# A change to a kernel

A Trainium2 kernel in raw Bass. Each change is traced through the code before it is run; then its result is given, and at the end why.

## The inputs

From the reference program:

~~~python
kernel_name = 'mk_xattn_seq_d4_seqx_r8_4fb54e'
~~~

The reference program's inputs, by name, type and shape:

~~~text
x: float32 [16, 128, 256]
ctx_2048: float32 [16, 128, 256]
mask_BxS2_ik0: int32 [16, 128]
mask_1x1xSxS2_fc1: float32 [1, 1, 128, 128]
mask_Bx1xSxS2_ff1: float32 [16, 1, 128, 128]
L0_xattn_Wq: float32 [16, 128]
L0_xattn_bq: float32 [16]
L0_xattn_Wk: float32 [16, 128]
L0_xattn_bk: float32 [16]
L0_xattn_Wv: float32 [128, 128]
L0_xattn_bv: float32 [128]
L1_xattn_q_w: float32 [256, 256]
L1_xattn_q_b: float32 [256]
L1_xattn_kv_w: float32 [256, 512]
L1_xattn_kv_b: float32 [512]
L1_xattn_out_w: float32 [256, 256]
L1_xattn_out_b: float32 [256]
L1_xattn_postnorm_w: float32 [256]
L1_xattn_mlp_w1: float32 [256, 1024]
L1_xattn_mlp_b1: float32 [1024]
L1_xattn_mlp_w2: float32 [1024, 256]
L1_xattn_mlp_b2: float32 [256]
L2_xattn_ln1_scale: float32 [256]
L2_xattn_ln1_offset: float32 [256]
L2_xattn_wq1: float32 [256, 2048]
L2_xattn_bq1: float32 [2048]
L2_xattn_wk1: float32 [256, 2048]
L2_xattn_bk1: float32 [2048]
L2_xattn_wv1: float32 [256, 2048]
L2_xattn_bv1: float32 [2048]
L2_xattn_wo1: float32 [2048, 256]
L2_xattn_bo1: float32 [256]
L2_xattn_bias_k1: float32 [1, 1, 16, 128]
L2_xattn_bias_v1: float32 [1, 1, 16, 128]
L2_xattn_ln2_scale: float32 [256]
L2_xattn_ln2_offset: float32 [256]
L2_xattn_wq2: float32 [256, 2048]
L2_xattn_bq2: float32 [2048]
L2_xattn_wk2: float32 [256, 2048]
L2_xattn_bk2: float32 [2048]
L2_xattn_wv2: float32 [256, 2048]
L2_xattn_bv2: float32 [2048]
L2_xattn_wo2: float32 [2048, 256]
L2_xattn_bo2: float32 [256]
L2_xattn_bias_k2: float32 [1, 1, 16, 128]
L2_xattn_bias_v2: float32 [1, 1, 16, 128]
L2_xattn_ln_mlp_scale: float32 [256]
L2_xattn_ln_mlp_offset: float32 [256]
L2_xattn_w_fc1: float32 [256, 1024]
L2_xattn_b_fc1: float32 [1024]
L2_xattn_w_fc2: float32 [1024, 256]
L2_xattn_b_fc2: float32 [256]
L3_xattn_ln1_s: float32 [256]
L3_xattn_ln1_b: float32 [256]
L3_xattn_w_qkv: float32 [256, 768]
L3_xattn_b_qkv: float32 [768]
L3_xattn_w_ao: float32 [256, 256]
L3_xattn_b_ao: float32 [256]
L3_xattn_ln2_s: float32 [256]
L3_xattn_ln2_b: float32 [256]
L3_xattn_w_q: float32 [256, 256]
L3_xattn_b_q: float32 [256]
L3_xattn_w_kv: float32 [256, 512]
L3_xattn_b_kv: float32 [512]
L3_xattn_w_co: float32 [256, 256]
L3_xattn_b_co: float32 [256]
L3_xattn_ln3_s: float32 [256]
L3_xattn_ln3_b: float32 [256]
L3_xattn_w1: float32 [256, 1024]
L3_xattn_b1: float32 [1024]
L3_xattn_w2: float32 [1024, 256]
L3_xattn_b2: float32 [256]
~~~

## The kernel

This version passes the check below. Parts that the changes do not touch are left out, as marked.

~~~python
from contextlib import ExitStack
import concourse.bass as bass
from concourse import mybir
F32 = mybir.dt.float32
F32R = mybir.dt.float32r
I32 = mybir.dt.int32
ALU = mybir.AluOpType
ACT = mybir.ActivationFunctionType
AX = mybir.AxisListType
P = 128
B, S, D = 16, 128, 256
DC = D // P
GB = 4
G = B // GB
T = GB * S
# ... lines 16 to 18 left out
QH = 4
H2, K2 = 16, 128
HG = 4
# ... lines 22 to 28 stand in the diff
L3_MLP3_SLACK, L3_MLP3_RATE = 4, 2.3
COLUMNS = {"L1_xattn_q_b": 2, "L1_kv_b_k": 2, "L1_kv_b_v": 2, "L1_xattn_postnorm_w": 2, "L1_xattn_mlp_b1": 8}
for _i in "12":
# ... lines 32 to 37 left out
class Slot:
    def __init__(self, t, full=None, empty=None):
        self.t, self.full, self.empty, self.after = t, full, empty, None
        self.taken, self.uses, self.fills, self.freed = False, 0, 0, None
class Use:
    def __init__(self, slot):
        self.slot, self.t, self.n, self.before, self.after = slot, slot.t, slot.uses, slot.freed, slot.after
class Ring:
    def __init__(self, slots):
        self.slots, self.n = list(slots), 0
    def full(self):
        return all(s.taken for s in self.slots)
    def spare(self):
        return not self.full()
    def take(self):
        assert not self.full(), "the ring is too short"
        while self.slots[self.n % len(self.slots)].taken:
            self.n += 1
        slot = self.slots[self.n % len(self.slots)]
        self.n += 1
        use = Use(slot)
        slot.taken, slot.uses = True, slot.uses + 1
        return use
# ... lines 61 to 69 left out
def run(stages):
    while True:
        try:
            next(stages)
        except StopIteration as end:
            return end.value
# ... lines 76 to 85 left out
        self.order, self.place, self.counts, self.sems, self.use, self.info = [], {}, {}, {}, {}, {}
    def emit(self, stage, *key, **info):
        n = self.counts.get(stage, 0)
        self.counts[stage] = n + 1
        assert (stage, *key) not in self.place, (stage, key)
        self.place[(stage, *key)] = n + 1
        self.order.append((stage, key))
        self.info[(stage, *key)] = info
    def sem(self, name):
        if name not in self.sems:
            self.sems[name] = self.ctx.enter_context(self.nc.semaphore(name.replace(".", "_").replace(":", "_")))
        return self.sems[name]
    def done(self, name, *key):
        stage = name.split(".")[1].split(":")[0]
        return self.sem(name), self.place[(stage, *key)]
    def event(self, ev):
        if ev is None:
            return None, 0
        if ev[0] == "full":
            u = self.use[ev[1:]]
            return u.slot.full, u.fill
        if ev[0] == "empty":
            u = self.use[ev[1:]]
            return u.slot.empty, u.n + 1
        if ev[0] == "dma":
            return self.sem(ev[1]), ev[2]
        return self.done(*ev)
# ... lines 113 to 117 left out
    def slot(self, ring, *key):
        self.use[key] = ring.take()
    def free(self, *key, by=None):
        slot = self.use[key].slot
        slot.taken, slot.freed = False, by
# ... lines 123 to 131 left out
    def wait_ge(self, sem, value):
        if value > 0 and self.made.get(sem.name, 0) < value:
            self.eng.wait_ge(sem, value)
            self.made[sem.name] = value
def f32(ap):
    return ap.bitcast(F32)
def matmul_split(e, out, st, mv, start, stop, check=True):
# ... lines 139 to 142 left out
PHASES = ("l0", "l1", "l2a", "l3")
class Kernel:
    def __init__(self, nc, ctx, a, out):
        self.nc, self.ctx, self.a, self.out = nc, ctx, a, out
# ... lines 147 to 153 stand in the diff
        return Ring([Slot(self.sb(f"{name}{i}", shape, dt, scope)) for i in range(n)])
    def banks(self, *ids):
        return Ring([self.bank_slots[i] for i in ids])
    def cols(self, name):
        at = 0
        for n, c in COLUMNS.items():
            if n == name:
                return self.columns[:, at:at + c]
            at += c
        raise KeyError(name)
# ... lines 164 to 166 left out
    def load_weight(self, name, src, engine, view=None):
        pl, w = self.pl, self.wts[name]
# ... lines 169 to 182 left out
    def norm(self, u, g, src, src_done, gain, shift, rms, eps, dst, after=None, split=True):
        pl = self.pl
        yield from pl.until(self.xn)
        pl.slot(self.xn, "xn", u)
        self.norms[u] = dict(split=split, g=g, src=src, src_done=src_done, gain=gain, shift=shift, rms=rms, eps=eps, dst=dst, st=self.st,
                             xn_stage=self.xn_stage, last=self.last_norm.get(id(self.st)))
        self.last_norm[id(self.st)] = u
        for half in range(2):
            pl.emit("norm_stats", u, half)
            yield
        pl.emit("norm_var", u)
        yield
        yield from self.pause()
        pl.emit("norm_rstd", u)
        yield
        yield from self.pause()
        stage = self.norms[u]["xn_stage"]
        yield
        yield from self.pause()
        for half in range(2):
            pl.emit(stage.split(".")[1], u, half)
            yield
        if after is not None:
            after()
        if split:
            yield from pl.until(self.ntmp)
            pl.slot(self.ntmp, "ntmp", u)
        yield
        yield from self.pause()
# ... lines 212 to 218 stand in the diff
                pl.emit("norm_split", u, c)
        pl.free("xn", u, by=("full", "norm_tr", u, DC - 1))
        if not split:
            yield from self.pause()
            return ("empty", "norm_tr", u, DC - 1)
        pl.free("ntmp", u, by=("dve.norm_split", u, DC - 1))
        yield
# ... lines 226 to 241 stand in the diff
            yield
    def bias_rows(self, key, g, bias, *events):
        self.pl.emit("x_bias", key, g=g, bias=bias, events=events)
# ... lines 245 to 250 left out
        return ("empty", kind, src, 1)
    def project_cols(self, p, w, off, src, src_done, bias, dst, dst_key):
        pl = self.pl
# ... lines 254 to 260 stand in the diff
    def project_rows(self, p, w, off, src, src_done, dst_key):
        pl = self.pl
        for h in range(2):
# ... lines 264 to 272 left out
        return dict(st=self.sb(name + "_st", [P, GB, 6], F32, scope), mv=self.sb(name + "_mv", [P, GB, 2], F32, scope),
                    rs=self.sb(name + "_rs", [P, 5, GB], F32, scope))
    def plan(self):
        nc, a, pl = self.nc, self.a, self.pl
# ... lines 277 to 287 left out
        self.bank_slots = [Slot(t, pl.sem(f"pe.bank_full:{i}"), pl.sem(f"any.bank_empty:{i}")) for i, t in enumerate(tiles)]
        self.four_slot = Slot(self.ps_four, pl.sem("pe.four_full"), pl.sem("any.four_empty"))
        self.high_slot = Slot(self.ps_high, pl.sem("pe.high_full"), pl.sem("any.high_empty"))
        pl.emit("const")
        for phase in (self.plan_l0_l1, self.plan_l2_attention, self.plan_l3):
            with ExitStack() as scope:
                phase(scope)
        for g in range(G):
            pl.emit("store", g, after=self.x_done[g])
    def plan_l0_l1(self, scope):
        pl, a = self.pl, self.a
# ... lines 299 to 310 stand in the diff
        with ExitStack() as raw_scope:
            for n, k, m in (("w2", FC, D), ("w1", DC, F)):
                self.mlp_raw["l1", n] = self.sb("l1_raw_" + n, [P, k, m], F32, raw_scope)
# ... lines 314 to 317 left out
        self.wts["l1_wq"] = dict(t=sb("l1_wq", [P, 2, DC, D], F32R))
# ... lines 319 to 324 left out
        self.barrier("l1")
        self.plan_l1(scope)
    def plan_l0(self, scope):
        pl, a = self.pl, self.a
# ... lines 329 to 333 left out
        scores, tr, acc, misc = self.banks(0, 1), self.banks(2, 3), self.banks(4, 5), self.banks(6, 7)
# ... lines 335 to 395 left out
    def plan_l1(self, scope):
        pl = self.pl
        self.phase, self.xn_stage = "l1", "act.norm_xa"
# ... lines 399 to 405 stand in the diff
        vv = [self.ring(f"l1_vv{i}", 1, [P, GB, 2, D], F32, scope) for i in range(2)]
        mask_i, keys = self.ring("l1_mask_i", 1, [P, GB, S], I32, scope), self.ring("l1_keys", 2, [P, GB, S], F32R, scope)
        self.mt, self.vv = [x.t for x in mt.slots], [x.slots[0].t for x in vv]
        four, high = Ring([self.four_slot]), Ring([self.high_slot])
        low = self.bank_slots[0:4]
        over = self.tr = self.misc = self.side = self.banks(0, 1, 2, 3)
        bk1, pw, b1 = (self.cols(n) for n in ("L1_kv_b_k", "L1_xattn_postnorm_w", "L1_xattn_mlp_b1"))
# ... lines 413 to 417 left out
        begun, ready, h_done = {}, {}, {}
        def begin(g):
            t = ("l1", g)
            yield from pl.until(xs)
            pl.slot(xs, "xs", t)
# ... lines 423 to 429 stand in the diff
            yield from pl.until(keys)
            pl.slot(mask_i, "mask_i", g)
            pl.slot(keys, "keys", g)
            pl.emit("l1_mask_load", g)
            yield from pl.until(kT)
            pl.slot(kT, "kT", t)
            for i, (src, done) in enumerate(((("ctx", g), None), (("xs", t), xs_done))):
                k_done = yield from self.project_cols(("l1_k", g, i), "l1_wk", 0, src, done, bk1, i, ("kT", t))
            yield from pl.until(qT)
            pl.slot(qT, "qT", t)
            q_done = yield from self.project_cols(("l1_q", g), "l1_wq", 0, ("xs", t), xs_done, self.cols("L1_xattn_q_b"),
                                                  None, ("qT", t))
            pl.emit("l1_key_mask", g)
            pl.free("mask_i", g, by=("dve.l1_key_mask", g))
            begun[g] = dict(xs_done=xs_done, q_done=q_done, k_done=k_done)
            yield
        def values(g):
            t = ("l1", g)
            for i, (src, done) in enumerate(((("ctx", g), None), (("xs", t), begun[g]["xs_done"]))):
                yield from pl.until(vv[i])
# ... lines 450 to 460 left out
        def heads(n):
            g = n // GB
            pl.slot(qp, "qp", n)
            pl.slot(kp, "kp", n)
            pl.emit("l1_heads", n, **begun[g])
            if n % GB == GB - 1:
                pl.free("qT", ("l1", g), by=("pool.l1_heads", n))
        def maxima(n, j):
            g = n // GB
            if j == 0:
                pl.slot(mt, "mt", n)
            pl.bank((four, high)[j], "four", n, "max", j)
# ... lines 473 to 478 stand in the diff
                pl.free("kT", ("l1", g), by=("full", "four", n, "max", 1))
                pl.free("keys", g, by=("full", "four", n, "max", 1))
# ... lines 481 to 512 left out
        def end(g):
# ... lines 514 to 519 left out
            for h in range(2):
                yield from pl.until(self.side)
                pl.bank(self.side, "out32", t, h)
                pl.emit("out32", t, h, w=self.l1_out_w, over=("pool.l1_ao", g * GB + GB - 1))
                pl.free("out32", t, h)
# ... lines 525 to 541 stand in the diff
                                            for g in range(1, G)))
        due = 0.0
        def fill(n):
# ... lines 545 to 551 left out
        for n in range(B + 1):
# ... lines 553 to 559 left out
            fill(n)
            if n < B:
                maxima(n, 1)
# ... lines 563 to 568 stand in the diff
                over_v(n - 1, 0)
                over_v(n - 1, 1)
# ... lines 571 to 596 stand in the diff
        for i, (n, k, m) in enumerate((("w2", FC, D), ("w1", DC, F))):
            self.mlp_w[phase, n] = self.sb(f"{phase}_{n}", [P, 2, k, m], F32R, scope), before[2 + i]
    def mlp_weights(self, phase, landed, parts=(("w1", 0), ("w2", 0), ("w1", 1), ("w2", 1))):
# ... lines 600 to 602 left out
    def mlp_input(self, u, m, hs_done):
        pl = self.pl
        yield from pl.until(self.mhs)
        pl.slot(self.mhs, "mhs", m)
        for c in range(DC):
# ... lines 608 to 616 stand in the diff
                pl.bank(self.misc, "up3", m, k)
                pl.emit("up3", m, k)
            if k == FC - 1:
                pl.free("mhs", m, by=("full", "up3", m, k))
            if k == 2:
                for i in range(2):
                    yield from pl.until(self.side)
                    pl.bank(self.side, "side", m, i)
            if k >= 2:
                pl.emit("down3", m, k - 2)
                pl.free("hid3", m, k - 2, by=("pe.down3", m, k - 2))
                yield
            if k < FC:
                pl.slot(self.hid3, "hid3", m, k)
# ... lines 631 to 638 stand in the diff
        sb = lambda n, s, dt=F32: self.sb(n, s, dt, scope)
        shapes = {**{k: [P, 2, DC, HG * K2] for k in ("wq", "wk", "wv")}, "wo": [P, 2, HG, D]}
        second = {k: Slot(sb(f"l2_{k}1", s, F32R)) for k, s in shapes.items()}
# ... lines 642 to 652 left out
        self.xn = self.ntmp = self.staging = staging
        V = self.ring("l2_V", 2, [P, GB, HG * K2], F32, scope)
# ... lines 655 to 657 left out
        self.st = self.norm_tiles("l2a", scope)
        self.tr, acc, proj, score_ring = self.banks(2, 3), self.banks(4, 5), self.banks(6, 7), self.banks(0, 1)
# ... lines 660 to 662 left out
        wslots, h_done = {}, {}
# ... lines 664 to 789 left out
        self.xn = self.ntmp = Ring([Slot(spare.t[:, 2 * i:2 * i + 2, :].rearrange("p b n -> p (b n)")) for i in range(2)])
        for k in shapes:
            W[k].slots[0].freed = ("dve.mlp_w", "l1", "w2", 1)
        self.slack = L2_SLACK
# ... lines 794 to 797 left out
        self.slack = 0
        self.xn = self.ntmp = staging
        spare.freed = ("dve.norm_split", ("l2a", 0, 2), DC - 1)
        for slot in (*second.values(), *late):
# ... lines 802 to 823 left out
        pl, a = self.pl, self.a
        self.phase, self.xn_stage = "l3", "act.norm_xa"
        sb = lambda n, s, dt=F32: self.sb(n, s, dt, scope)
        cols = {n: self.cols("L3_xattn_" + n)
                for n in ("ln1_s", "ln1_b", "ln2_s", "ln2_b", "ln3_s", "ln3_b", "b_qkv", "b_q", "b_kv", "b1")}
# ... lines 829 to 836 left out
        self.work = self.xn = self.staging = self.ring("l3_work", 2, [P, GB * D], F32, scope)
# ... lines 838 to 840 left out
        self.st = self.norm_tiles("l3", scope)
        hsr = self.ring("l3_hs", 2, [P, DC * T], F32, scope)
        qp, kT = self.ring("l3_qp", 2, [P, DC, 2, GB, S], F32, scope), self.ring("l3_kT", 2, [P, DC, GB, 1, S], F32, scope)
# ... lines 844 to 847 left out
        four, over = Ring([self.four_slot]), self.banks(4, 5, 6, 7)
        self.tr = self.misc = self.side = self.banks(*range(8))
        begun, ready, h_done = {}, {}, {}
# ... lines 851 to 1009 left out
        sm, pt = self.ring("l3_sm", 2, [P, 16, S], F32, attention), self.ring("l3_pt", 2, [P, 4, 4 * S], F32, attention)
        MS = self.ring("l3_mask2_", 2, [P, 2, GB, S], F32, attention)
        for slot in (*sm.slots, *pt.slots, *MS.slots):
            slot.freed = last
        self.xn_stage = "act.norm_xa"
        pl.emit("four_taken", "l3", emptied=[(slot.empty, slot.uses) for slot in self.bank_slots[0:4]])
        self.tr = self.misc = self.side = over
        self.slack = L3_SLACK
# ... lines 1018 to 1051 left out
        self.xn_stage = "dve.norm_xn"
        pl.emit("four_given", "l3", emptied=[(self.four_slot.empty, self.four_slot.uses)])
        self.tr = self.misc = self.side = self.banks(*range(8))
        self.slack = L3_MLP3_SLACK
# ... lines 1056 to 1064 left out
        nm = self.norms[u]
# ... lines 1066 to 1075 left out
    def sync_program(self, e):
        pl, a, q = self.pl, self.a, Queue(e)
        sem, use = pl.sem, pl.use
# ... lines 1079 to 1120 left out
        def l2_w_load(k, at, hg):
            u, n = use["l2_staging", k, at, hg], str(at + 1)
            q.wait_ge(*pl.event(u.before))
            if k == "wo":
                src = a["L2_xattn_wo" + n][hg * HG * K2:(hg + 1) * HG * K2, :].rearrange("(c p) n -> p c n", p=P)
                dst = u.t[:].rearrange("p (c n) -> p c n", c=HG)
            else:
                src = a[f"L2_xattn_{k}{n}"].rearrange("(c p) n -> p c n", p=P)[:, :, hg * HG * K2:(hg + 1) * HG * K2]
                dst = u.t[:].rearrange("p (c n) -> p c n", c=DC)
# ... lines 1130 to 1153 left out
        stages = dict(const=const, l0_loads=l0_loads, l1_loads=l1_loads, load_group=load_group, w_kv_load=w_kv_load,
# ... lines 1155 to 1157 left out
                      phase=lambda name: self.phase_start(q, e, name))
# ... lines 1159 to 1161 left out
        q.wait_ge(sem("sp.store"), 16 * G)
        e.nop()
    def gpsimd_program(self, e):
        pl, q = self.pl, Queue(e)
        sem, use = pl.sem, pl.use
# ... lines 1167 to 1185 left out
            for t in (*self.mt, *self.vv):
                e.memset(t[:], 0.0).then_inc(sem("pool.l1_const"), 1)
        def l1_heads(n):
            f, b, t = pl.info["l1_heads", n], n % GB, ("l1", n // GB)
            qp, kp, qT, kT = use["qp", n], use["kp", n], use["qT", t].t, use["kT", t].t
            q.wait_ge(sem("dve.const"), 2)
            q.wait_ge(*pl.event(f["q_done"]))
            q.wait_ge(*pl.event(f["k_done"]))
            q.wait_ge(*pl.event(qp.before))
            for i in range(2):
                e.tensor_scalar(qp.t[:, :, i, :], qT[:, :, b, :], self.parity[:, i:i + 1], 0.0, ALU.mult, ALU.add)
            q.wait_ge(*pl.event(kp.before))
            for i in range(2):
                ins = e.tensor_scalar(kp.t[:, :, i, :].rearrange("p j (s t) -> p j s t", s=2), kT[:, :, b],
                                      self.parity[:, i:i + 1], self.spare_row[:, i:i + 1], ALU.mult, ALU.add)
            ins.then_inc(sem("pool.l1_heads"), 1)
        def l0_scores(b):
            pr, mx = use["prob", b].t, use["mx", b].t
            q.wait_ge(*pl.done("dve.l0_scores:r", b))
            e.tensor_tensor(pr[:], pr[:], mx[:, 2, :].unsqueeze(2).to_broadcast([P, 2, D]), ALU.mult).then_inc(
                sem("pool.l0_scores"), 1)
        def w_pool(name, c0):
            f = pl.info["w_pool", name, c0]
            t = self.wts[name]["t"]
            st = use["staging", name, c0].t[:, 0:f["m"] * f["n"]].rearrange("p (c n) -> p c n", c=f["m"])
            hi, lo = (t[:, s, c0:c0 + f["m"], :] for s in (0, 1))
            q.wait_ge(*pl.event(f["landed"]))
            e.tensor_scalar(hi, st, 1.0, 1.0, ALU.mult, ALU.mult).then_inc(sem("pool.w_pool:hi"), 1)
            q.wait_ge(*pl.done("pool.w_pool:hi", name, c0))
            e.tensor_tensor(lo, st, f32(hi), ALU.subtract).then_inc(sem("pool.w_pool"), 1)
        def w_kv(i):
            st = use["staging", "l1_wkv"].t[:].rearrange("p (c n s) -> p c n s", c=DC, s=2)[:, :, :, i]
            hi, lo = self.wkv[:, i, 0], self.wkv[:, i, 1]
            q.wait_ge(*pl.event(pl.info["w_kv_load",]["landed"]))
            e.tensor_scalar(hi, st, 1.0, 1.0, ALU.mult, ALU.mult).then_inc(sem("pool.w_kv:hi"), 1)
            q.wait_ge(*pl.done("pool.w_kv:hi", i))
            e.tensor_tensor(lo, st, f32(hi), ALU.subtract).then_inc(sem("pool.w_kv"), 1)
        def l2_w(k, at, hg, half):
# ... lines 1224 to 1226 left out
            st = u[:].rearrange("p (c n) -> p c n", c=c)[:, cs]
# ... lines 1228 to 1233 left out
        def norm_rstd(u):
            nm = self.norms[u]
# ... lines 1236 to 1254 left out
            e.tensor_tensor(x, x, f["bias"][:].unsqueeze(1).to_broadcast([P, GB, D]), ALU.add).then_inc(sem("pool.x_bias"), 1)
# ... lines 1256 to 1285 left out
        def l1_y0(g):
            ys, u = use["ys", g].t[:].rearrange("p (b d) -> p b d", b=GB), use["ys", g]
# ... lines 1288 to 1307 left out
        def l3_mask2(g):
            ms = use["mask2", g].t
            q.wait_ge(*pl.event(pl.info["l3_mask2_load", g]["landed"]))
            e.tensor_scalar(ms[:, 1], ms[:, 0], -1.0, 40000.0, ALU.add, ALU.mult).then_inc(sem("pool.l3_mask2"), 1)
        stages = dict(const=const, l0_scores=l0_scores, w_pool=w_pool, w_kv=w_kv, l2_w=l2_w, x_bias=x_bias, norm_rstd=norm_rstd, l3_const=l3_const, l3_scores=l3_scores, l1_ao=l1_ao, l3_ao=l3_ao, l1_const=l1_const,
                      l1_heads=l1_heads, l1_y0=l1_y0, l2_k=l2_k, l2_norm=l2_norm, l3_mask2=l3_mask2,
                      phase=lambda name: self.phase_start(q, e, name))
# ... lines 1315 to 1317 left out
    def scalar_program(self, e):
        pl, q = self.pl, Queue(e)
        sem, use = pl.sem, pl.use
# ... lines 1321 to 1323 left out
        def l0_project(b):
# ... lines 1325 to 1328 left out
            e.activation(qk.t[:, 1, :], bk.t[0:D0, D:2 * D], ACT.Identity, bias=self.bk0[:, 0:1]).then_inc(bk.slot.empty, 1)
# ... lines 1330 to 1332 left out
            q.wait_ge(*pl.done("dve.l0_project:v", b))
            e.activation(self.ctxT[:, 0, :, h], bv.t[:, 2 * P:4 * P].rearrange("p (c n) -> p c n", c=2), ACT.Copy).then_inc(
                sem("act.l0_project"), 1)
        def l0_scores(b):
            bk, pr, mx = use["l0_scores", b], use["prob", b], use["mx", b].t
            q.wait_ge(*pl.done("dve.l0_scores:m", b))
            q.wait_ge(*pl.event(pr.before))
            table(ACT.Exp)
            for c in range(2):
                ins = e.activation(pr.t[:, c, :], bk.t[:, c * D:(c + 1) * D], ACT.Exp, bias=mx[:, 0, c:c + 1],
# ... lines 1343 to 1348 stand in the diff
            e.activation(xs.t[:, 0, c, :], bk.t, ACT.Copy).then_inc(sem("act.l1_xT"), 1)
        def table(func):
            if func in (ACT.Exp, ACT.Ln) and self.table_set != "natural_log_exp_and_others":
# ... lines 1352 to 1355 left out
        def norm_xa(u, half):
            nm = self.norms[u]
            rs, xn = nm["st"]["rs"], use["xn", u]
            if half == 0:
                q.wait_ge(*pl.done("pool.norm_rstd", u))
                q.wait_ge(*pl.event(xn.before))
            for b in (2 * half, 2 * half + 1):
                ins = e.activation(xn.t[:].rearrange("p (b d) -> p b d", b=GB)[:, b, :], self.rows_of(u, b), ACT.Identity,
# ... lines 1364 to 1369 stand in the diff
            q.wait_ge(*pl.event(tmp.before))
            e.activation(tmp.t[:].rearrange("p (c t) -> p c t", c=DC)[:, c, :], bk.t, ACT.Identity,
                         scale=nm["gain"][:, c:c + 1], bias=nm["shift"][:, c:c + 1] if nm["shift"] is not None else 0.0
# ... lines 1373 to 1378 stand in the diff
            q.wait_ge(*pl.event(dst.before))
            e.activation(out, bk.t.rearrange("p (b t) -> p b t", b=GB), ACT.Identity, bias=f["bias"][:, j:j + 1]).then_inc(
                bk.slot.empty, 1)
        def l1_probs(n, s):
            bk, pt = use["four", n, "prob", s], use["pt", n, s]
            q.wait_ge(*pl.event(("full", "four", n, "prob", s)))
            q.wait_ge(*pl.event(pt.before))
# ... lines 1386 to 1391 left out
        def hid3(m, k):
# ... lines 1393 to 1397 left out
            e.activation(bk.t, bk.t, f["func"], bias=f["b1"][:, k:k + 1]).then_inc(sem("act.hid3"), 1)
        def l3_keys(kind, g, j):
            f, bk = pl.info["l3_keys", kind, g, j], use["cols", (kind, g, "keys"), j]
            dst = use[f["dst"]]
            q.wait_ge(*pl.event(("full", "cols", (kind, g, "keys"), j)))
            q.wait_ge(*pl.event(dst.before))
            e.activation(dst.t[:, j, :, 0, :], bk.t.rearrange("p (b t) -> p b t", b=GB), ACT.Identity,
                         bias=self.l3_cols["b_qkv"][:, 2 + j:3 + j]).then_inc(bk.slot.empty, 1)
        def l3_queries(kind, g, j):
            f, bk = pl.info["l3_queries", kind, g, j], use["cols", (kind, g, "queries"), j]
            dst = use[f["dst"]]
            q.wait_ge(sem("dve.l3_const:q"), 2)
            q.wait_ge(*pl.event(("full", "cols", (kind, g, "queries"), j)))
            q.wait_ge(*pl.event(dst.before))
# ... lines 1412 to 1415 left out
        def l3_probs(n):
            bk, pt = use["four", "l3", n, 1], use["pt", n]
# ... lines 1418 to 1493 left out
    def vector_program(self, e):
        pl, q = self.pl, Queue(e)
        sem, use = pl.sem, pl.use
# ... lines 1497 to 1548 left out
        def l0_loads():
            q.wait_ge(sem("sp.l0_small"), 96)
            e.tensor_scalar(self.ones[:], self.wvT[:], 0.0, 1.0, ALU.mult, ALU.add).then_inc(sem("dve.l0_loads"), 1)
        def l0_project(b):
# ... lines 1553 to 1556 left out
            e.tensor_copy(v.t[:].rearrange("p c n -> p (c n)"), bv.t[:, 0:2 * P]).then_inc(sem("dve.l0_project:v"), 1)
            hi, lo = self.ctxT[:, 0, :, h], self.ctxT[:, 1, :, h]
            q.wait_ge(*pl.done("act.l0_project", b))
            e.tensor_tensor(lo, bv.t[:, 2 * P:4 * P].rearrange("p (c n) -> p c n", c=2), f32(hi), ALU.subtract).then_inc(
                bv.slot.empty, 1)
        def l0_scores(b):
            bk, mx = use["l0_scores", b], use["mx", b]
            q.wait_ge(*pl.event(("full", "l0_scores", b)))
            q.wait_ge(*pl.event(mx.before))
            e.tensor_reduce(mx.t[:, 0, :], bk.t.rearrange("p (c n) -> p c n", c=2), AX.X, ALU.max, negate=True).then_inc(
                sem("dve.l0_scores:m"), 1)
            q.wait_ge(*pl.event(("empty", "l0_scores", b)))
            e.reciprocal(mx.t[:, 2, :], mx.t[:, 1, :]).then_inc(sem("dve.l0_scores:r"), 1)
        def l0_values(b):
            bk, pt = use["l0_tr", b], use["probT", b]
            q.wait_ge(*pl.event(("full", "l0_tr", b)))
            q.wait_ge(*pl.event(pt.before))
            e.tensor_copy(pt.t[:].rearrange("p m n -> p (m n)"), bk.t).then_inc(bk.slot.empty, 1)
        def l0_out(b):
            bk, x = use["l0_out", b], self.x_tok[:, b, :]
            q.wait_ge(*pl.event(("full", "l0_out", b)))
            e.scalar_tensor_tensor(out=x, in0=bk.t[:, 0:D], scalar=self.bv0[:, 0:1], in1=x, op0=ALU.add,
                                   op1=ALU.add).then_inc(bk.slot.empty, 1)
        def w_dve(name, c0):
            f = pl.info["w_dve", name, c0]
            t = self.wts[name]["t"]
            st = use["staging", name, c0].t[:, 0:f["m"] * f["n"]].rearrange("p (c n) -> p c n", c=f["m"])
            hi, lo = (t[:, s, c0:c0 + f["m"], :] for s in (0, 1))
            q.wait_ge(*pl.event(f["landed"]))
            e.tensor_copy(hi, st).then_inc(sem("dve.w_dve:hi"), 1)
# ... lines 1587 to 1595 stand in the diff
            q.wait_ge(*pl.event(ky.before))
            e.tensor_scalar(ky.t[:], mi[:], 0.0, NEG, ALU.is_equal, ALU.mult).then_inc(sem("dve.l1_key_mask"), 1)
        def out32(t, h):
# ... lines 1599 to 1603 left out
            q.wait_ge(*pl.event(("full", "out32", t, h)))
            e.tensor_tensor(y, y, bk.t.rearrange("p (b d) -> p b d", b=2), ALU.add).then_inc(bk.slot.empty, 1)
        def norm_stats(u, half):
            nm = self.norms[u]
            st = nm["st"]["st"]
            q.wait_ge(*pl.event(nm["src_done"]))
            if nm["src"] is not None:
                q.wait_ge(*pl.event(("empty", "out32", u, 0)))
# ... lines 1612 to 1614 left out
        def norm_var(u):
            nm = self.norms[u]
            st, mv, rs = (nm["st"][k] for k in ("st", "mv", "rs"))
# ... lines 1618 to 1621 left out
            if not nm["rms"]:
                self.rms += 1
                q.wait_ge(sem("dve.norm_rms"), self.rms)
                if nm["last"] is not None:
                    q.wait_ge(*pl.done("pool.norm_rstd", nm["last"]))
                if nm["xn_stage"] == "act.norm_xa":
                    e.tensor_scalar(rs[:, 1, :], mv[:, :, 0], -1.0, None, ALU.mult)
                e.tensor_scalar(rs[:, 3, :], mv[:, :, 1], nm["eps"], None, ALU.add).then_inc(sem("dve.norm_var"), 1)
# ... lines 1630 to 1639 left out
        def norm_xn(u, half):
            nm = self.norms[u]
            mv, rs = nm["st"]["mv"], nm["st"]["rs"]
            xn = use["xn", u]
# ... lines 1644 to 1646 left out
            for b in (2 * half, 2 * half + 1):
                dst = xn.t[:].rearrange("p (b d) -> p b d", b=GB)[:, b, :]
# ... lines 1649 to 1653 left out
        def norm_split(u, c):
            nm = self.norms[u]
            tmp = use["ntmp", u].t[:].rearrange("p (c t) -> p c t", c=DC)[:, c, :]
            dst = use[nm["dst"]]
# ... lines 1658 to 1768 left out
        def l2_tr(n):
            bk, pt = use["l2_tr", n], use["l2_probT", n]
            q.wait_ge(*pl.event(("full", "l2_tr", n)))
            q.wait_ge(*pl.event(pt.before))
            e.tensor_copy(pt.t[:], bk.t).then_inc(bk.slot.empty, 1)
        def l2_values(n):
# ... lines 1775 to 1777 left out
            e.scalar_tensor_tensor(out=ao[:, 1, :], in0=bk.t, scalar=self.cols(f"L2_xattn_bv{at + 1}")[:, hd:hd + 1],
                                   in1=f32(ao[:, 0, :]), op0=ALU.add, op1=ALU.subtract).then_inc(bk.slot.empty, 1)
        def l2_bw(at, hg):
            bk, n = use["l2_bw", at, hg], str(at + 1)
            if hg == 0:
                q.wait_ge(sem("sp.columns"), 16)
                e.tensor_tensor(self.dv[:], self.cols("L2_xattn_bias_v" + n), self.cols("L2_xattn_bv" + n),
                                ALU.subtract).then_inc(sem("dve.l2_bw:d"), 1)
                if at:
                    q.wait_ge(*pl.event(("full", "l2_bw", at - 1, H2 // HG - 1)))
                    q.wait_ge(*pl.done("pe.l2_out_bias", at - 1, G - 1))
                else:
                    e.tensor_scalar(self.dsel[:].rearrange("p i a c -> p i (a c)"), self.ident[:, 0:1].unsqueeze(2).to_broadcast(
                        [P, 2, H2 * H2]), 0.0, None, ALU.mult).then_inc(sem("dve.l2_bw:z"), 1)
# ... lines 1792 to 1796 left out
                e.tensor_tensor(lo, self.dv[:], f32(hi), ALU.subtract).then_inc(sem("dve.l2_bw:s"), 1)
            q.wait_ge(*pl.event(("full", "l2_bw", at, hg)))
            if hg == 0:
                e.tensor_copy(self.BW[:], bk.t[0:H2, 0:D]).then_inc(bk.slot.empty, 1)
            else:
                q.wait_ge(*pl.event(("empty", "l2_bw", at, hg - 1)))
# ... lines 1803 to 1809 stand in the diff
                      l2_v=l2_v, l2_scores=l2_scores, l2_norm=l2_norm, l2_tr=l2_tr,
                      l2_values=l2_values, l2_bw=l2_bw, phase=lambda name: self.phase_start(q, e, name))
        for stage, key in pl.order:
            if stage in stages:
                stages[stage](*key)
    def tensor_program(self, e):
        pl, q = self.pl, Queue(e)
        sem, use = pl.sem, pl.use
# ... lines 1818 to 1831 left out
        def l0_project(b):
# ... lines 1833 to 1846 left out
        def l0_scores(b):
# ... lines 1848 to 1853 left out
        def l0_values(b):
# ... lines 1855 to 1861 left out
        def l0_out(b):
            v, pt = use["v", b].t, use["probT", b].t
# ... lines 1864 to 1869 left out
        def l1_xT(g, c):
# ... lines 1871 to 1914 left out
        def l1_probs(n, s):
            kp, qa = use["kp", n].t, use["qa", n].t
# ... lines 1917 to 1924 left out
        def l1_over(n, j):
            f, b, t = pl.info["l1_over", n, j], n % GB, ("l1", n // GB)
            pt, vv = [use["pt", n, s].t for s in range(2)], [use["vv", t, s].t for s in range(2)]
            q.wait_ge(*pl.event(f["v_done"]))
            for s in range(2):
                q.wait_ge(*pl.event(("empty", "four", n, "prob", s)))
# ... lines 1931 to 1947 left out
        def out32(t, h):
            f, ao = pl.info["out32", t, h], use["ao", t].t
            wo = f["w"]
            q.wait_ge(*pl.event(f["over"]))
# ... lines 1952 to 1955 left out
                    ins = e.matmul(bk.t[:, b * D:(b + 1) * D], ao[:, j, 2 * h + b, :], wo[:, j, :], start=j == 0, stop=j == DC - 1)
            ins.then_inc(bk.slot.full, 1)
        def up3(m, k):
# ... lines 1959 to 1965 stand in the diff
                                   c == 0, c == DC - 1)
            ins.then_inc(bk.slot.full, 1)
        def down3(m, k):
            f, hid = self.mlps[m], [use["hid3", m, k].t[:, i, :] for i in range(2)]
            w = self.mlp_halves(f["phase"], "w2")
            q.wait_ge(*pl.done("dve.mlp_w", f["phase"], "w2", 2 * k // FC))
            q.wait_ge(*pl.event(("empty", "up3", m, k)))
            banks = [fill("side", m, i) for i in range(2)]
# ... lines 1974 to 1976 left out
            ins.then_inc(sem("pe.down3"), 1)
        def norm_tr(u, c):
            xn = use["xn", u].t[:].rearrange("p (b d) -> p b d", b=GB)
            q.wait_ge(*pl.done(self.norms[u]["xn_stage"], u, 1))
            bk = fill("norm_tr", u, c)
            for b in range(GB):
                ins = e.transpose(bk.t[:, b * S:(b + 1) * S], xn[:, b, c * P:(c + 1) * P], self.ident[:])
            ins.then_inc(bk.slot.full, 1)
        def cols(p, j):
            f = pl.info["cols", p, j]
            w, src = self.wts[f["w"]], self.halves(f["src"])
            q.wait_ge(*pl.event(w["done"]))
            q.wait_ge(*pl.event(f["src_done"]))
            bk = fill("cols", p, j)
            for c in range(DC):
                ins = matmul_split(e, bk.t, [w["t"][:, s, c, f["off"] + j * P:f["off"] + (j + 1) * P] for s in (0, 1)],
                                   [src[:, s, c, :] for s in (0, 1)], c == 0, c == DC - 1)
            ins.then_inc(bk.slot.full, 1)
        def rows(p, h, stage="rows"):
# ... lines 1996 to 1998 left out
            q.wait_ge(*pl.event(f["src_done"]))
# ... lines 2000 to 2013 left out
        def plain_cols(f, key):
            hs = use[f["hs"]].t[:].rearrange("p (c t) -> p c t", c=DC)
# ... lines 2016 to 2210 left out
~~~

## The check

Each version is built for the chip and then run in the instruction-level simulator with its race detector on. The run must end, and the outputs must be finite and agree with the reference within bounds. A version can fail by a data race, a semaphore race, a deadlock, NaN or inf, wrong values, a read of memory that it has not written, or a refusal by the build. The simulator fills memory that was never written with NaN and refuses most reads of bytes that still belong to an earlier tile. The race detector takes semaphore waits and drains, with what follows from them, as order. Queue order serves between TensorE's matmuls and transposes, except in the row-tile case below; on another engine it does not order a compute instruction's write after an earlier compute instruction's read, whatever the distance. It also counts as data races, when nothing orders them, two engines on one PSUM bank and 32-partition quadrant, reads included; two matmuls from different row tiles of one tiling mode into one bank and quadrant; and two Pool instructions in which different Q7 cores both read or both write the same 16 partitions, the cores being counted from each operand's start partition. A wait on an engine's compute instruction covers its earlier compute instructions. Most reads of SBUF or PSUM bytes last written under another tensor's name are refused, padding included.

## Change 1, to the kernel above

~~~diff
--- before.py
+++ after.py
@@ -22,7 +22,7 @@
 F = 1024
 FC = F // P
 NEG = -1.0e30
-L1_RATE, L1_SLACK = (0.7, 1.0, 1.0, 0.9), 1
+L1_RATE, L1_SLACK = (0.7, 0.85, 0.85, 0.85), 1
 L2_SLACK = 2
 L3_RATE, L3_SLACK = 2.1, 2
 L3_MLP2_SLACK, L3_MLP2_RATES = 12, (5.0, 9.5, 9.5)
@@ -147,7 +147,7 @@
         self.pl = Plan(nc, ctx)
         self.norms, self.mlps, self.outs, self.nas, self.wts = {}, {}, {}, {}, {}
         self.x_done, self.dma_n = [None] * G, {}
-        self.last_norm, self.slack, self.mlp_w, self.mlp_raw = {}, 0, {}, {}
+        self.last_norm, self.slack, self.evac, self.mlp_w, self.mlp_raw = {}, 0, "act", {}, {}
     def sb(self, name, shape, dt=F32, scope=None):
         return (scope or self.ctx).enter_context(self.nc.sbuf_tensor(name, shape, dt))
     def ring(self, name, n, shape, dt=F32, scope=None):
@@ -212,7 +212,7 @@
         for c in range(DC):
             yield from pl.until(self.tr)
             pl.bank(self.tr, "norm_tr", u, c)
-            pl.emit("norm_tr", u, c)
+            pl.emit("norm_tr", u, c, by=self.evac)
             pl.free("norm_tr", u, c)
             yield
             if split:
@@ -226,16 +226,16 @@
         return ("dve.norm_split", u, DC - 1)
     def within(self, stages, tr, work, st, xn_stage):
         while True:
-            here = self.tr, self.misc, self.side, self.work, self.xn, self.st, self.xn_stage
+            here = self.tr, self.misc, self.side, self.work, self.xn, self.ntmp, self.st, self.xn_stage
             self.tr = self.misc = self.side = tr
-            self.work = self.xn = work
+            self.work = self.xn = self.ntmp = work
             self.st, self.xn_stage = st, xn_stage
             try:
                 next(stages)
             except StopIteration:
                 return
             finally:
-                self.tr, self.misc, self.side, self.work, self.xn, self.st, self.xn_stage = here
+                self.tr, self.misc, self.side, self.work, self.xn, self.ntmp, self.st, self.xn_stage = here
             yield
     def pause(self):
         for _ in range(self.slack):
@@ -254,7 +254,7 @@
         for j in range(DC):
             yield from pl.until(self.misc)
             pl.bank(self.misc, "cols", p, j)
-            pl.emit("cols", p, j, w=w, off=off, src=src, src_done=src_done, bias=bias, dst=dst, dst_key=dst_key)
+            pl.emit("cols", p, j, w=w, off=off, src=src, src_done=src_done, bias=bias, dst=dst, dst_key=dst_key, by=self.evac)
             pl.free("cols", p, j)
             yield
         return ("empty", "cols", p, DC - 1)
@@ -299,12 +299,14 @@
         self.phase = "l01"
         sb = lambda n, s, dt=F32: self.sb(n, s, dt, scope)
         with ExitStack() as mlp_scope:
-            self.mlp_tiles("l1", mlp_scope, (("pool.l1_heads", B - 1), ("full", "four", B - 1, "prob", 1), ("full", "over", B - 1),
+            last_hs = Slot(self.sb("l1_hs3", [P, 2, DC, T], F32R, mlp_scope))
+            last_hs.freed = ("pool.l1_heads", B - 1)
+            self.mlp_tiles("l1", mlp_scope, (None, ("full", "four", B - 1, "prob", 1), ("full", "over", B - 1),
                                              ("full", "four", B - 1, "max", 1)))
         ring = lambda n, k, s: self.ring("l1_" + n, k, s, F32, scope)
-        self.l1_buf = dict(qT=ring("qT", 2, [P, DC, GB, S]), kp=ring("kp", 2, [P, DC, 2, 2 * S]), pt=ring("pt", 2, [P, 4, 4 * S]),
-                           kT=ring("kT", 2, [P, DC, GB, 2, S]), work=ring("work", 2, [P, GB * D]), hs=ring("hs", 4, [P, DC * T]))
-        self.l1_buf["hs"].slots.reverse()
+        self.l1_buf = dict(qT=ring("qT", 2, [P, DC, GB, S]), kp=ring("kp", 2, [P, DC, 2, 2 * S]), pt=ring("pt", 2, [P, 4, 4 * S]), kT=ring("kT", 2, [P, DC, GB, 2, S]),
+                           work=ring("work", 2, [P, GB * D]))
+        self.l1_buf["hs"] = Ring([*self.ring("l1_hs", 3, [P, 2, DC, T], F32R, scope).slots[::-1], last_hs])
         self.l1_st = self.norm_tiles("l1", scope)
         self.l1_ob, self.l1_b2, self.l1_out_w = sb("l1_ob", [P, D]), sb("l1_b2", [P, D]), sb("l1_out_w", [P, DC, D])
         self.l1_buf["ao"] = ring("ao", 2, [P, DC, GB, S])
@@ -399,7 +401,7 @@
         sb = lambda n, s, dt=F32: self.sb(n, s, dt, scope)
         self.st, self.slack = self.l1_st, L1_SLACK
         xs, qT, kT, kp, pt, hs, ao = (self.l1_buf[k] for k in ("xs", "qT", "kT", "kp", "pt", "hs", "ao"))
-        self.work = self.xn = self.l1_buf["work"]
+        self.work = self.xn = self.ntmp = self.l1_buf["work"]
         qp = self.ring("l1_qp", 2, [P, DC, 2, S], F32, scope)
         mt, qa = self.ring("l1_mt", 2, [P, 4 * S], F32, scope), self.ring("l1_qa", 2, [P, 4, S], F32, scope)
         rec = self.ring("l1_rec", 2, [P, 2 * S], F32, scope)
@@ -423,7 +425,7 @@
             for c in range(DC):
                 yield from pl.until(self.tr)
                 pl.bank(self.tr, "l1_xT", g, c)
-                pl.emit("l1_xT", g, c, x_done=self.x_done[g])
+                pl.emit("l1_xT", g, c, x_done=self.x_done[g], by=self.evac)
                 pl.free("l1_xT", g, c)
                 yield
             xs_done = ("empty", "l1_xT", g, DC - 1)
@@ -473,6 +475,7 @@
             pl.emit("l1_max", n, j, emptied=[(slot.empty, slot.uses) for slot in low] if j == 0 else ())
             pl.free("four", n, "max", j)
             if j == 0:
+                over.n = 0
                 for i, slot in enumerate(low):
                     slot.after = (pl.sem("dve.l1_max:a"), n + 1) if i < 2 else (self.four_slot.empty, self.four_slot.uses)
             if j == 1 and n % GB == GB - 1:
@@ -525,17 +528,16 @@
                 yield
             pl.free("ao", t, by=("full", "out32", t, 1))
             yield from pl.until(hs)
-            pl.slot(hs, "hs", t)
+            pl.slot(hs, "mhs", t)
             def rows_done():
                 pl.free("ys", g, by=(self.norms[t]["xn_stage"], t, 1))
                 self.bias_rows(t, g, self.l1_b2, ("pool.l1_y0", g), ("full", "l1_xT", g, DC - 1))
-            h_done[g] = yield from self.norm(t, g, ("ys", g), ("empty", "out32", t, 1), pw, None, True, 1e-6, ("hs", t), rows_done,
-                                             split=False)
-        def mlp_in(g):
-            return self.mlp_input(("hs", ("l1", g)), ("l1", g), h_done[g])
+            h_done[g] = yield from self.norm(t, g, ("ys", g), ("empty", "out32", t, 1), pw, None, True, 1e-6, ("mhs", t), rows_done)
         def mlp(g):
             t = ("l1", g)
-            yield from self.mlp_split(t, "l1", b1, ACT.Gelu_apprx_tanh, (lambda: mlp_in(g + 1)) if g + 1 < G else None)
+            while g not in h_done:
+                yield
+            yield from self.mlp_split(t, "l1", b1, ACT.Gelu_apprx_tanh, h_done[g])
             self.x_done[g] = self.x_add(t, g, t, ("pool.x_bias", t))
         run(begin(0))
         rest = chain(values(0), begin(1), *(alternate(chain(values(g), begin(g + 1) if g + 1 < G else iter(())), end(g - 1))
@@ -563,6 +565,8 @@
             else:
                 next(weights)
                 next(weights)
+            if n + 1 < B and (n + 1) // GB in begun:
+                heads(n + 1)
             if n > 0:
                 while (n - 1) // GB not in ready:
                     next(rest)
@@ -571,26 +575,27 @@
             fill(n)
             if n < B:
                 run(shifted(n))
-            if n + 1 < B:
+            if n + 1 < B and ("l1_heads", n + 1) not in pl.place:
                 while (n + 1) // GB not in begun:
                     next(rest)
                 heads(n + 1)
             fill(n)
             if n < B:
                 probs(n, 0)
+            self.evac = "dve"
             fill(n)
+            self.evac = "act"
         run(rest)
         for slot in self.bank_slots[4:8]:
             slot.after = (self.high_slot.empty, self.high_slot.uses)
-        run(mlp_in(0))
-        self.l1_mlps = [self.within(mlp(g), self.banks(0, 1, 4, 5), self.work, self.st, "dve.norm_xn") for g in range(G)]
+        self.l1_mlps = [self.within(mlp(g), self.banks(0, 1, 3, 4, 5, 6), self.work, self.st, "dve.norm_xn") for g in range(G)]
         self.l1_last = self.within(chain(weights, last), self.banks(2, 3, 6, 7), self.work, self.st, "dve.norm_xn")
         while ("out32", ("l1", G - 1), 1) not in pl.place:
             next(self.l1_mlps[0])
             next(self.l1_last)
         self.barrier("l2a")
     def mlp_tiles(self, phase, scope, before):
-        self.mhs = self.ring(phase + "_mhs", 1, [P, 2, DC, T], F32R, scope)
+        self.mhs = self.ring(phase + "_mhs", 0 if phase == "l1" else 1, [P, 2, DC, T], F32R, scope)
         self.hid3 = self.ring(phase + "_hid", 2, [P, 2, T], F32R, scope)
         for slot in (*self.mhs.slots, *self.hid3.slots):
             slot.freed = before[0 if slot in self.mhs.slots else 1]
@@ -608,9 +613,9 @@
             pl.emit("mhs", m, c, src=u, src_done=hs_done)
             yield
         pl.free(*u, by=("dve.mhs", m, DC - 1))
-    def mlp_split(self, m, phase, b1, func, beside=None):
+    def mlp_split(self, m, phase, b1, func, in_done=None):
         pl = self.pl
-        self.mlps[m] = dict(phase=phase, b1=b1, func=func, down="pe.down3")
+        self.mlps[m] = dict(phase=phase, b1=b1, func=func, down="pe.down3", in_done=in_done or ("dve.mhs", m, DC - 1))
         for k in range(FC + 2):
             if k < FC:
                 yield from pl.until(self.misc)
@@ -631,8 +636,6 @@
                 pl.emit("hid3", m, k)
                 pl.free("up3", m, k)
                 yield
-            if k == FC and beside is not None:
-                yield from beside()
     def plan_l2_attention(self, scope):
         pl, a = self.pl, self.a
         self.phase, self.xn_stage = "l2a", "dve.norm_xn"
@@ -1343,6 +1346,8 @@
                                    accum_out=mx[:, 1, c:c + 1])
             ins.then_inc(bk.slot.empty, 1)
         def l1_xT(g, c):
+            if pl.info["l1_xT", g, c]["by"] != "act":
+                return
             bk, xs = use["l1_xT", g, c], use["xs", ("l1", g)]
             q.wait_ge(*pl.event(("full", "l1_xT", g, c)))
             q.wait_ge(*pl.event(xs.before))
@@ -1364,6 +1369,8 @@
                                    scale=rs[:, 4, b:b + 1], bias=0.0 if nm["rms"] else rs[:, 0, b:b + 1])
             ins.then_inc(sem("act.norm_xa"), 1)
         def norm_tr(u, c):
+            if pl.info["norm_tr", u, c]["by"] != "act":
+                return
             nm, bk = self.norms[u], use["norm_tr", u, c]
             tmp = use["ntmp", u] if nm["split"] else use[nm["dst"]]
             q.wait_ge(*pl.event(("full", "norm_tr", u, c)))
@@ -1373,6 +1380,8 @@
                          ).then_inc(bk.slot.empty, 1)
         def cols(p, j):
             f, bk = pl.info["cols", p, j], use["cols", p, j]
+            if f["by"] != "act":
+                return
             dst = use[f["dst_key"]]
             out = dst.t[:, j] if f["dst"] is None else dst.t[:, j, :, f["dst"], :]
             q.wait_ge(*pl.event(("full", "cols", p, j)))
@@ -1587,9 +1596,33 @@
             q.wait_ge(*pl.done("dve.w_dve:hi", name, c0))
             e.tensor_tensor(lo, st, f32(hi), ALU.subtract).then_inc(sem("dve.w_dve"), 1)
         def l1_xT(g, c):
-            bk, xs = use["l1_xT", g, c], use["xs", ("l1", g)].t
-            q.wait_ge(*pl.done("act.l1_xT", g, c))
-            e.tensor_tensor(xs[:, 1, c, :], bk.t, f32(xs[:, 0, c, :]), ALU.subtract).then_inc(bk.slot.empty, 1)
+            bk, xs = use["l1_xT", g, c], use["xs", ("l1", g)]
+            if pl.info["l1_xT", g, c]["by"] == "act":
+                q.wait_ge(*pl.done("act.l1_xT", g, c))
+            else:
+                q.wait_ge(*pl.event(("full", "l1_xT", g, c)))
+                q.wait_ge(*pl.event(xs.before))
+                e.tensor_copy(xs.t[:, 0, c, :], bk.t).then_inc(sem("act.l1_xT"), 1)
+                q.wait_ge(*pl.done("act.l1_xT", g, c))
+            e.tensor_tensor(xs.t[:, 1, c, :], bk.t, f32(xs.t[:, 0, c, :]), ALU.subtract).then_inc(bk.slot.empty, 1)
+        def norm_tr(u, c):
+            if pl.info["norm_tr", u, c]["by"] != "dve":
+                return
+            nm, bk, tmp = self.norms[u], use["norm_tr", u, c], use["ntmp", u]
+            q.wait_ge(*pl.event(("full", "norm_tr", u, c)))
+            q.wait_ge(*pl.event(tmp.before))
+            e.tensor_scalar(tmp.t[:].rearrange("p (c t) -> p c t", c=DC)[:, c, :], bk.t, nm["gain"][:, c:c + 1], None,
+                            ALU.mult).then_inc(bk.slot.empty, 1)
+        def cols(p, j):
+            f, bk = pl.info["cols", p, j], use["cols", p, j]
+            if f["by"] != "dve":
+                return
+            dst = use[f["dst_key"]]
+            out = dst.t[:, j] if f["dst"] is None else dst.t[:, j, :, f["dst"], :]
+            q.wait_ge(*pl.event(("full", "cols", p, j)))
+            q.wait_ge(*pl.event(dst.before))
+            e.tensor_scalar(out, bk.t.rearrange("p (b t) -> p b t", b=GB), f["bias"][:, j:j + 1], None, ALU.add).then_inc(
+                bk.slot.empty, 1)
         def l1_key_mask(g):
             mi, ky = use["mask_i", g].t, use["keys", g]
             q.wait_ge(sem("sp.l1_mask"), 16 * pl.place["l1_mask_load", g])
@@ -1803,7 +1836,7 @@
                 e.tensor_tensor(self.BW[:], self.BW[:], bk.t[0:H2, 0:D], ALU.add).then_inc(bk.slot.empty, 1)
         self.rms = 0
         stages = dict(const=const, l1_const=l1_const, rows2=rows2, l1_max=l1_max, l1_shift=l1_shift,
-                      out32=out32, l0_loads=l0_loads, l0_project=l0_project, l0_scores=l0_scores, l0_values=l0_values, l0_out=l0_out, w_dve=w_dve,
+                      out32=out32, norm_tr=norm_tr, cols=cols, l0_loads=l0_loads, l0_project=l0_project, l0_scores=l0_scores, l0_values=l0_values, l0_out=l0_out, w_dve=w_dve,
                       l1_xT=l1_xT, l1_key_mask=l1_key_mask, norm_stats=norm_stats, norm_var=norm_var,
                       mlp_w=mlp_w, mhs=mhs, hid3=hid3, norm_xn=norm_xn, norm_split=norm_split, x_add=x_add, rows=rows,
                       l3_const=l3_const, l3_scores=l3_scores, l3_shift=l3_shift, l3_values=l3_values,
@@ -1959,7 +1992,7 @@
             f = self.mlps[m]
             w, hs = self.mlp_halves(f["phase"], "w1"), [use["mhs", m].t[:, i] for i in range(2)]
             q.wait_ge(*pl.done("dve.mlp_w", f["phase"], "w1", 2 * k // FC))
-            q.wait_ge(*pl.done("dve.mhs", m, DC - 1))
+            q.wait_ge(*pl.event(f["in_done"]))
             bk = fill("up3", m, k)
             for c in range(DC):
                 ins = matmul_split(e, bk.t, [half[:, c, k * P:(k + 1) * P] for half in w], [half[:, c, :] for half in hs],
~~~

### Trace

1. Hunks in order.
 - `L1_RATE` for groups 1 to 3 becomes 0.85.
 - `self.evac = "act"` is added, and `norm_tr`, `cols` and `l1_xT` carry it as `by`.
 - `within` also saves and sets `self.ntmp`.
 - The L1 `hs` ring goes from four F32 tiles of [P, DC*T] to three F32R tiles of [P, 2, DC, T] plus `last_hs`, allocated in `mlp_scope`.
 - `self.ntmp` becomes the L1 `work` ring.
 - `over.n = 0` is set at each `maxima(n, 0)`.
 - `end(g)` norms straight into `("mhs", t)` with a split, so `mlp_in` and `beside` go.
 - `heads(n + 1)` may be emitted earlier.
 - `evac` is "dve" for the last `fill(n)` of an iteration.
 - The MLP bank ring becomes 0, 1, 3, 4, 5, 6, and the L1 `mhs` ring has no slots.
 - ACT skips stages marked "dve". DVE gains `norm_tr`, `cols` and a second form of `l1_xT`.
 - `up3` waits on `in_done`.

2. New operands. DVE `cols` is `e.tensor_scalar(out, bk.t..., f["bias"][:, j:j + 1], None, ALU.add)`: one PSUM input, a [P,1] scalar, an SBUF output. DVE `norm_tr` multiplies by `gain`; the L1 norm passes `None` for `shift`, so dropping the bias loses nothing. The copy into `xs.t[:, 0, c, :]` writes an F32R tile as `w_dve` does with `e.tensor_copy(hi, st)`. Under the Trainium skill's PSUM page VectorE may read PSUM and may take one PSUM tensor input, so all three are legal.

3. Does the semaphore `act.l1_xT`, now raised from two engines, race? Suppose (g,0) is ACT and (g,1) is DVE: DVE first passes its wait for (g,0), then raises the next count, so order holds. Suppose (g,0) is DVE and (g,1) is ACT: ACT could raise the count while DVE waits for its own value. ACT waits on `("full", "l1_xT", g, 1)` from PE. "dve" is set only for the last `fill(n)`, so a switch back to ACT falls in iteration n+1. There `maxima(n+1, 0)` carries `emptied=[(slot.empty, slot.uses) for slot in low]`, covering banks 0 to 3. If it precedes the first fill of that iteration (the call stands in omitted lines), PE passes those empties before the later transpose, and DVE's final `bk.slot.empty` increment comes after its own wait. This would order the pair.

4. Are bank-empty semaphores, raised by either engine, a new race? Each bank is refilled by PE only after its previous empty. Exactly one of ACT and DVE evacuates a given `cols` or `norm_tr`, because the guards are `!= "act"` and `!= "dve"`. For `l1_xT` only the DVE subtraction raises empty, in either form. One increment per use remains.

5. Does waiting for the second column still cover the first? `project_cols` returns only `("empty", "cols", p, DC - 1)`. With both columns on ACT, that wait covers the earlier one; with a split it need not. For DVE then ACT, the PE takeover of step 3 lies between, so the second column's full follows the first one's empty. For ACT then DVE in one iteration, no such takeover is printed.

6. That second case, followed into `l1_heads`. Pool waits `q_done`, `k_done`, `qp.before` and `kp.before`. A split key pair is covered if the query projection comes in a later iteration, through the takeover. A split query pair remains: q column 0 on ACT in an earlier fill of iteration n, q column 1 on DVE in the last. With two `qp` slots, the head of item 4 waits on a release by item 2's shift, which follows its maxima. A pair emitted before `maxima(2, 0)` is therefore covered. A pair split inside iteration 2, followed by an early `heads(4)` in iteration 3, would not be covered by the printed waits.

7. Does the plan produce that split? For group 1, `rest` is `chain(values(0), begin(1), ...)`. At rate 0.7 or 0.85, if each fill adds one rate, a last fill gives at most about one step. For later groups `alternate(...)` interleaves `end(g-1)`, so likely two q columns seldom take neighbouring steps. If `begin` is late, `while (n + 1) // GB not in begun: next(rest)` finishes it under "act". The bodies of `fill` and `values` are left out, so the exact step cannot be fixed. The hazard is narrow and not established.

8. The norm path. In `norm`, `ys` and `xn` can hold both `work` slots; `after()` runs `rows_done`, which frees `ys`, before `pl.until(self.ntmp)`. A slot thus becomes available, so no cycle is evident here. Its `freed` is `(xn_stage, t, 1)`, and both evacuation forms wait `tmp.before`. `ntmp` is freed by `norm_split` of DC-1. DVE performs `norm_split` for both columns, so a mixed `norm_tr` pair does not lose coverage as in step 5.

9. `hs` slots. Groups 0, 1 and 2 take the three reversed tiles, and group 3 takes `last_hs`. Its 8 KiB matches the old L1 `mhs` tile in the same scope and keeps `("pool.l1_heads", B - 1)`. `up3` reads `use["mhs", m].t[:, i]`, matching [P, 2, DC, T], and waits on `dve.norm_split`. `mlp` yields until `h_done` has g, so that event exists. The slot is freed after the last `up3`. The wait of `norm_split` on its destination stands in omitted lines.

10. Space. Ordinary `hs` grows from 16 KiB to 24 KiB per partition, and the `mlp_scope` tile only replaces `mhs`. The total cannot be formed, since many allocations are omitted. L2 overlays may shift by the same 8 KiB; some of their release events are omitted too.

11. Earlier heads. `heads(n + 1)` follows `maxima(n, 1)`, and the two-deep `qp` and `kp` rings hold n and n+1. The guard `("l1_heads", n + 1) not in pl.place` prevents a second emission. Pool then waits only on work emitted before it.

12. MLP banks. Banks 3 and 6 are also in the ring of `l1_last`, but both rings share the same `Slot` objects, so `taken` excludes double use. The loop sets `slot.after` to `high_slot.empty` for 4 to 7; bank 3 has its own from `maxima`. Setting `over.n = 0` only moves the search start, and `take` skips taken slots.

13. Weighing. The riskiest new access is Pool's read of `qT` and `kT` after two-engine evacuation. DVE-to-ACT changes close by the `emptied` wait of `maxima`; an ACT-to-DVE query split is a possible data race, limited to one place in the schedule. Next come the shifted L2 overlay and the space growth, neither shown to fail. No certain fault follows from the printed lines, so the forecast leans to a pass, with a data race as the main alternative.

Verdict before the run: it passes the check (chance of passing: 60 in 100).

### Result

The version failed with a data race.

~~~text
RaceCondition: Single-core race (core 0)
READ(l1_qT0) without proper synchronization with prior op WRITE(l1_qT0) which is Activation instruction #167, but this READ is only synchronized with Activation instructions through #166.
Prior Instruction I-2127 : ACT Activation wait:S[pool_l1_heads]>=4 out=[dt.float32@l1_qT0_set:[[1024, 128], [1, 512]]] in=[dt.float32@ps_four_set+1536:[[2048, 128], [1, 512]], dt.float32@columns_set:[[228, 128], [1, 1]], 1, 0] func=ActivationFunctionType.Identity  update:S[any_bank_empty_3]++1
Current Instruction I-327 :  PL TensorScalarPtr wait:S[any_bank_empty_0]>=23 out=[dt.float32@l1_qp0_set:[[512, 128], [256, 2], [1, 128]]] in=[dt.float32@l1_qT0_set:[[1024, 128], [512, 2], [1, 128]], dt.float32@parity_set:[[2, 128], [1, 1]], 0] op0=AluOpType.mult reverse0=False op1=AluOpType.add reverse1=False apply_transpose=False is_tensor_scalar_addr=False is_scalar_tensor_tensor=False is_tensor_tensor_scan=False negate_second_output=False 
~~~

## Trying a fix

Steps 5 and 6 found it, for another group: ACT #167 writes `l1_qT0` and raises `any_bank_empty_3`; Pool's read, printed with a wait for `any_bank_empty_0` at 23, is synchronized with ACT only through #166. `l1_heads` must wait for every query and key column; PE's key reads likely follow it.

~~~diff
--- before.py
+++ after.py
@@ -1190,9 +1190,10 @@
                 e.memset(t[:], 0.0).then_inc(sem("pool.l1_const"), 1)
         def l1_heads(n):
-            f, b, t = pl.info["l1_heads", n], n % GB, ("l1", n // GB)
+            g, b, t = n // GB, n % GB, ("l1", n // GB)
             qp, kp, qT, kT = use["qp", n], use["kp", n], use["qT", t].t, use["kT", t].t
             q.wait_ge(sem("dve.const"), 2)
-            q.wait_ge(*pl.event(f["q_done"]))
-            q.wait_ge(*pl.event(f["k_done"]))
+            for p in (("l1_k", g, 0), ("l1_k", g, 1), ("l1_q", g)):
+                for j in range(DC):
+                    q.wait_ge(*pl.event(("empty", "cols", p, j)))
             q.wait_ge(*pl.event(qp.before))
             for i in range(2):
~~~

All six column evacuations now precede Pool's reads, whichever engine made them. Their events are planned before `heads`, so no wait cycle arises, and PE refills a bank only after its earlier empty, so later increments stay ordered. No space changes. The remaining risk is a fault hidden so far: the shared `act.l1_xT` count or the shifted L2 overlays, both resting partly on left-out lines. A pass is more likely than not. Chance of passing: 77 in 100.

The patched version passed the check.

The pass bears out that `l1_heads` needed the events of both query columns. Which of Pool's waits bank 0's count of 23 belongs to is not settled by the message. The patch cures the fault; where one engine evacuates a pair, the wait on its first column is redundant. It gives up no part of the change. The key waits were not tested alone, PE's key reads rest on left-out lines, and the version was not run on a chip.

## Why change 1 failed

By the check, a wait on an engine's compute instruction covers that engine's earlier compute instructions; a DVE increment covers an ACT write only where DVE's own waits lead back to it. ACT evacuating both columns protected these lines before. On a chip the result could be wrong too: the Trainium skill's architecture overview says engines run in parallel and synchronize only through semaphores, so Pool could read stale queries (not run).

The trace in hindsight. Step 7 went wrong. Steps 5 and 6 had the mechanism; step 7 set it aside because "two q columns seldom take neighbouring steps" and called the hazard "narrow and not established".

The two q columns do take neighbouring steps of `rest`: `alternate(...)` advances `end(g-1)` in the same step as `begin`. Column 0 in an earlier fill of an iteration and column 1 in its last fill, followed by an early `heads` in the next iteration, can be enough, and the "at most about one step" that step 7 allows the last fill suffices for that. The forced `next(rest)` under "act" was no reassurance: that path runs only when the next group has not begun in time.

Step 6 worked only group 1 (`heads(4)`); the message's `pool_l1_heads>=4` points to group 2. Step 13 called the split "limited to one place in the schedule", although the last `fill(n)` of every iteration runs under "dve", and ranked the race below a pass although no printed wait closed it. The patched `l1_heads` waits on each column, so its reads no longer depend on where the split falls.

To carry over. When a change lets two engines share a group of writes that used to belong to one, check every consumer that waits on the last write alone: it needs a wait reaching each engine's last write, and a rarely taken split is not a closing argument.
